# A change to a kernel

A Trainium2 kernel in raw Bass. Each change is traced through the code before it is run; then its result is given, and at the end why.

## The inputs

From the reference program:

~~~python
kernel_name = 'mk_xattn_ffn_d1_seqx_r8_a7a450'
~~~

The reference program's inputs, by name, type and shape:

~~~text
x: float32 [16, 128, 256]
ctx_1024: float32 [16, 128, 128]
L0_xattn_Wq: float32 [256, 2048]
L0_xattn_Wk: float32 [128, 2048]
L0_xattn_Wv: float32 [128, 2048]
L0_xattn_Wo: float32 [2048, 256]
L0_xattn_gq: float32 [128]
L0_xattn_gk: float32 [128]
L0_ffn_w_gate: float32 [1024, 256]
L0_ffn_w_up: float32 [1024, 256]
L0_ffn_w_down: float32 [256, 1024]
L0_ffn_ln_weight: float32 [1024]
~~~

## The kernel

This version passes the check below. Parts that the changes do not touch are left out, as marked.

~~~python
from contextlib import ExitStack
import concourse.bass as bass
from concourse import mybir
from concourse.alu_op_type import AluOpType as ALU
F32 = mybir.dt.float32
F16 = mybir.dt.float16
ACT = mybir.ActivationFunctionType
AX_X = mybir.AxisListType.X
P = 128
B, SQ, DM = 16, 128, 256
SKV, CD = 128, 128
H, D = 16, 128
INNER = H * D
FF = 1024
KT = DM // P
G, HG = 4, 4
GW = HG * D
NT = B * G
FJ = FF // P
ATT_EPS = 1e-5
LN_EPS = 1e-5
Q_EPS = 1e-5
RMS_EPS = 1e-6
TINY = 1e-15
ROUND = 12582912.0
TOP = 4096.0
H_SCALE = 256.0
Q_SHIFT = 2.0 ** -13
SQ_SHIFT = 2.0 ** -21
K_SCALE = 256.0
P_SCALE = 32768.0
O_SHIFT = 2.0 ** -15
TOP_A = 2.0 ** 15
SUM_SHIFT = 2.0 ** -3
AT_SSQ, AT_S, AT_X, AT_O, AT_E = 1, 3, 4, 6, 7
AT_T, AT_GU, AT_HT, AT_DN, AT_FO = 1, 2, 5, 6, 7
FFN_AT = NT + AT_X - AT_GU - 1
F_CHUNKS = 12
FW = 3 * KT * FF // F_CHUNKS
PREP_AT = NT - 2
ROOTS_ON, CENTER_ON = 1, 2
LN_FIRST = (PREP_AT - AT_E - 1) // G
XB = 4
W_CHUNKS = 6
A_AT = {3: (0, 4), 4: (4, 6), 5: (6, 8)}
TOT_AT = 2
SQ_AT = {0: (0, 2), 1: (2, 4), 2: (4, 6)}
STAT_AT = {1: (1, 2), 2: (2, 3), 3: (3, 4)}
ROOT_AT = {1: (1, 2), 3: (2, 4)}
APPLY_AT = {0: (2, 4), 2: (4, 8), 4: (8, 12), 6: (12, 16)}
LN_AT = {'first': (0, 1), 0: (1, 2), 2: (2, 3), 3: (3, 4), 4: (4, 5), 5: (5, 6), 6: (6, 8)}
C_AT = {2: (0, 1), 3: (1, 4)}
ABS_AT = {5: 0, 6: 1, 7: 2}
LN_BANK = (0, 1, 0, 0, 0, 0, 0, 1)
SLOTS = 4
def build_program(nc, xP, ctxP, ctxT, wqP, wk, wvP, woP, gq, gk, wgP, wuP, wdP, lnw, out):
    stack = ExitStack()
    with stack:
        def sb(name, shape, dt=F32):
            return stack.enter_context(nc.sbuf_tensor(name, shape, dt))
        def pb(name, shape, dt=F32):
            return stack.enter_context(nc.psum_tensor(name, shape, dt))
        def sem(name):
            return stack.enter_context(nc.semaphore(name))
# ... lines 65 to 85 left out
        qhl = sb("qhl", [P, 4, 2, GW], F16)
        phl = sb("phl", [P, 2, 2, GW], F16)
        pT = sb("pT", [P, 2, 2, GW], F16)
        ohl = sb("ohl", [P, 2, 2, GW], F16)
# ... lines 90 to 110 left out
        epsk = sb("epsk", [P, 2])
        mulq = sb("mulq", [P, 1])
        osc = sb("osc", [P, 1])
        tmp = sb("tmp", [P, 8])
        kjunk = sb("kjunk", [P, GW], F16)
        kss = sb("kss", [P, 2, HG])
        kqe = sb("kqe", [P, 2, 2 * HG])
        rkq = sb("rkq", [P, 4, 2 * HG])
        qsq = work[:, 2 * GW:4 * GW].rearrange("p (s n) -> p s n", s=2)
        smax_sb = sb("smax", [P, 2, HG])
        nbias = sb("nbias", [P, 2, HG])
        pe = work[:, 4 * GW:6 * GW].rearrange("p (s n) -> p s n", s=2)
        pn = work[:, 6 * GW:8 * GW].rearrange("p (s n) -> p s n", s=2)
        psm = sb("psm", [P, 2, HG])
        rinv = sb("rinv", [P, 2, HG])
        pss = sb("pss", [P, 2, HG])
        hf = work[:, 0:XB * DM].rearrange("p (s n) -> p s n", s=XB)
        junk0 = work[:, 6 * GW:8 * GW].bitcast(F16)
        junk1 = wvo[:, 0:2 * GW].bitcast(F16)
        def hf_of(b):
            return hf[:, b % XB, :]
        KQ = pb("KQ", [P, 2 * GW])
        SO = pb("SO", [P, 2 * GW])
        QB = KQ[:, GW:2 * GW]
        SB, OB = SO[:, 0:GW], SO[:, GW:2 * GW]
        TK = pb("TK", [P, 2 * GW], F16)
        EB = pb("EB", [P, 512])
        TM = pb("TM", [P, 2 * GW])
        TPf, MB = TM[:, 0:GW], TM[:, GW:2 * GW]
        TKf = TK[:, :].bitcast(F32)
        KB = (KQ[:, 0:GW], TKf)
        c_psum = TPf[:, 16:16 + 2 * HG].rearrange("p (s h) -> p s h", s=2)
        smax_ps = TPf[:, 0:2 * HG].rearrange("p (s h) -> p s h", s=2)
        def smax_of(b, s):
            return smax_sb[:, s, :] if isinstance(b, int) and b < 2 else smax_ps[:, s, :]
        A_banks = (OB, EB[:, :])
        LN_banks = (TPf, EB[:, :], OB, SB)
# ... lines 148 to 189 left out
        khi_ok = sem("khi_ok")
        klo_ok = sem("klo_ok")
        kT_in = [sem(f"kT_in{i}") for i in range(2)]
        root_ok = sem("root_ok")
        q_ps = sem("q_ps")
        qhi_ok = sem("qhi_ok")
        qlo_ok = sem("qlo_ok")
        qsq_ok = sem("qsq_ok")
        ssq_ps = sem("ssq_ps")
        qse_ok = sem("qse_ok")
        s_ps = sem("s_ps")
        smax_ok = sem("smax_ok")
        nb_ok = sem("nb_ok")
        exp_ok = sem("exp_ok")
        rinv_ok = sem("rinv_ok")
        pss_ok = sem("pss_ok")
        pn_ok = sem("pn_ok")
        phi_ok = sem("phi_ok")
        plo_ok = sem("plo_ok")
        pT_in = [sem(f"pT_in{i}") for i in range(2)]
        o_ps = sem("o_ps")
        ohi_ok = sem("ohi_ok")
        olo_ok = sem("olo_ok")
        e_ps = sem("e_ps")
        x1_ok = sem("x1_ok")
        absum = sb("absum", [P, 3])
        wmean = sb("wmean", [P, 3])
        cst_ok = sem("cst_ok")
        winv = sb("winv", [P, F_CHUNKS])
        wm127 = sb("wm127", [P, 3])
        rmse = sb("rmse", [P, 1])
# ... lines 221 to 237 left out
        def slots(ap, n):
            return ap.rearrange("p (s n) -> p s n", s=n)
# ... lines 240 to 285 left out
        def straight(step, lo, hi):
            for s in range(lo, hi):
                step(s // G, s % G)
        def steps(eng, fill, early, step, drain, ffn):
            straight(fill, 0, G)
            straight(early, G, 2 * G)
            with eng.Fori(2, 2 + F_CHUNKS) as b:
                for g in range(G):
                    step(b, g)
            straight(drain, G * (2 + F_CHUNKS), FFN_AT)
            for s in range(2 * G):
                if FFN_AT + s < NT + AT_E + 1:
                    drain((FFN_AT + s) // G, (FFN_AT + s) % G)
                ffn(s // G, s % G)
            with eng.Fori(2, B // G) as b:
# ... lines 301 to 303 left out
        def live(b, g, off, n=NT):
            return not isinstance(b, int) or 0 <= G * b + g - off < n
        def now(b, g):
            return G * b + g if isinstance(b, int) else -1
        def batch(b, g, off):
            return b + (g - off) // G
        def need(eng, s, b, g, off, back=0):
            k = g - off + 1 - back
            if isinstance(b, int):
                if G * b + k > 0:
                    eng.wait_ge(s, G * b + k)
            else:
                eng.wait_ge(s, b * G + k)
        def need_dma(eng, s, b, g, off, back=0):
            k = g - off - back
            if isinstance(b, int):
                if G * b + k >= 0:
                    eng.wait_ge(s, 16 * ((G * b + k) // 2 + 1))
            else:
                eng.wait_ge(s, b * (8 * G) + 16 * (k // 2 + 1))
        def pairs(matmul, out, left, right, start, stop):
            for n, (i, j) in enumerate(((0, 0), (0, 1), (1, 0))):
                last = matmul(out, lhsT=left(i), rhs=right(j), start=start and n == 0, stop=stop and n == 2)
            return last
        def heads(ap):
            return ap.rearrange("p (h n) -> p h n", h=HG)
        def spread(ap, n):
            return ap.rearrange("p (h a) -> p h a", a=1).to_broadcast([P, HG, n])
        def part(n, c):
            return lambda i: (wks[:, i, c] if n == "k" else wqs[:, i, :, c])
        def group_cols(g):
            return slice(g * GW, (g + 1) * GW)
        def c_cols(g):
            return lambda i: cTs[:, i, group_cols(g)]
        def k_split(g):
            return part("k", group_cols(g)), wk_f[:, group_cols(g)], 5 if g else 2
        def q_split(g):
            return part("q", group_cols(g)), wq_f[:, g, :, :], 4 if g else 0
        splits = [q_split(0), (c_cols(0), cT_f[:, group_cols(0)], 1), k_split(0)]
        for g in range(1, G):
# ... lines 344 to 346 left out
        HI_AT = {'start': (0, 3), 1: (3, 9), 2: (9, 11), 4: (11, 12)}
        LO_AT = {'start': (0, 1, 2), 0: (3, 4, 5, 6, 7), 1: (8,), 5: (9, 10), 6: (11,)}
        W_SPLIT, CT_SPLIT = 9, 12
        ln_parts = (slice(0, LN_FIRST), slice(LN_FIRST, B))
        @block.sync
        def _(sp):
            def x_load(i):
                c = slice(XB * i, XB * i + XB)
                sp.dma_start(xs[:, c, :], xP[:, c, :]).then_inc(x_in[i], 16)
# ... lines 356 to 367 left out
            def k_transpose(t):
                if 1 <= t <= NT:
                    k = t - 1
                    sp.wait_ge(klo_ok, k + 1)
                    if k >= 2:
                        sp.wait_ge(s_ps, k - 1)
                    sp.dma_start_transpose(kT[:, k % 2, :, :].rearrange("p a (h n) -> p (a h) n", h=HG),
                                           khl[:, k % 2, :, :].rearrange("p a n -> p (a n)")).then_inc(kT_in[k % 2], 16)
            for t in range(NT + 4):
# ... lines 377 to 387 left out
                if t >= 4:
# ... lines 389 to 392 left out
                    sp.dma_start_transpose(pT[:, k % 2, :, :].rearrange("p a (h n) -> p (a h) n", h=HG),
                                           phl[:, k % 2, :, :].rearrange("p a n -> p (a n)")).then_inc(pT_in[k % 2], 16)
                if t < NT - 1:
                    k_transpose(t)
# ... lines 397 to 402 left out
        def _(pool):
# ... lines 404 to 417 left out
            def roots(lo, hi):
                pool.wait_ge(stats, hi)
                c = slice(XB * lo, XB * hi)
                pool.tensor_tensor(rstd[:, c], rstd[:, c], negh[:, c], ALU.pow).then_inc(rstd_ok, 1)
            roots(0, 1)
            def c_low(i):
                c = slice(XB * i, XB * i + XB)
                pool.wait_ge(c_hi, i + 1)
                pool.tensor_tensor(cs[:, 1, c, :], c_f[:, c, :], cs[:, 0, c, :], ALU.subtract).then_inc(c_lo, 1)
            def ffn_roots(i):
                c = ln_parts[i]
                pool.wait_ge(f_va, i + 1)
                pool.tensor_tensor(fvar[:, c], fvar[:, c], negh[:, c], ALU.pow).then_inc(f_rs, 1)
            def ffn_roots_first(b, g):
                if now(b, g) == PREP_AT + ROOTS_ON:
                    ffn_roots(0)
            def roots_at(b, g):
                if now(b, g) in ROOT_AT:
                    roots(*ROOT_AT[now(b, g)])
            def A_root(b, g):
                if now(b, g) == TOT_AT:
                    pool.wait_ge(totA_ok, 1)
                    pool.tensor_tensor(nrmA[:, :], nrmA[:, :], negh[:, 0:2], ALU.pow).then_inc(nrmA_ok, 1)
            def p_scaled(b, g):
                if live(b, g, AT_X):
                    s = (g - AT_X) % 2
                    need(pool, rinv_ok, b, g, AT_X)
                    need(pool, plo_ok, b, g, AT_X, 2)
                    pool.tensor_tensor(heads(pn[:, s, :]), heads(pe[:, s, :]), spread(rinv[:, s, :], SKV),
                                       ALU.mult).then_inc(pn_ok, 1)
            def kq_roots(b, g):
                if live(b, g, 0, NT + 1):
                    if live(b, g, 0):
                        need(pool, kse_ok, b, g, 0)
                    need(pool, qse_ok, b, g, 1)
                    need(pool, klo_ok, b, g, 0, 4)
                    need(pool, exp_ok, b, g, 0, 5)
                    pool.tensor_tensor(rkq[:, g % 4, :], kqe[:, g % 2, :], negh[:, 0:2 * HG],
                                       ALU.pow).then_inc(root_ok, 1)
            def c_lows(b, g):
                for i in range(*C_AT.get(now(b, g), (0, 0))):
                    c_low(i)
            def p_low(b, g):
                if live(b, g, AT_X):
                    s = (g - AT_X) % 2
                    need(pool, phi_ok, b, g, AT_X)
                    need_dma(pool, pT_in[s], b, g, AT_X, 2)
                    pool.tensor_tensor(phl[:, s, 1, :], pn[:, s, :], phl[:, s, 0, :],
                                       ALU.subtract).then_inc(plo_ok, 1)
            def fill(b, g):
                A_root(b, g)
                c_lows(b, g)
                roots_at(b, g)
                kq_roots(b, g)
            def early(b, g):
                c_lows(b, g)
                roots_at(b, g)
                p_scaled(b, g)
                p_low(b, g)
                A_root(b, g)
                kq_roots(b, g)
            def step(b, g):
                p_scaled(b, g)
                kq_roots(b, g)
                p_low(b, g)
            def drain(b, g):
                ffn_roots_first(b, g)
                p_scaled(b, g)
                kq_roots(b, g)
                p_low(b, g)
# ... lines 488 to 520 left out
        def _(act):
# ... lines 522 to 524 left out
            def copy_scaled(o, i, s):
                return act.activation(o, i, ACT.Copy, scale=s)
            def ln_high(at):
                for i in range(*LN_AT.get(at, (0, 0))):
                    act.wait_ge(hT_ps, i + 1)
                    act.copy(hT[:, 0, :, 2 * i * SQ:(2 * i + 2) * SQ],
                             LN_banks[LN_BANK[i]].rearrange("p (k n) -> p k n", k=KT)).then_inc(hhi_ok, 1)
            def absolutes(i, s, src, o):
                act.wait_ge(s, 16)
                act.wait_ge(asum_ok, i)
                act.activation(junk0[:, 0:src.shape[1]], src, ACT.Abs, scale=SUM_SHIFT, accum_out=o).then_inc(asum_ok, 1)
# ... lines 536 to 539 left out
            def split(at):
                for dst, src, n in splits[slice(*HI_AT.get(at, (0, 0)))]:
                    if n > 3:
                        act.wait_ge(scl_ok, 2)
                    copy_scaled(dst(0), src, scl[:, n:n + 1]).then_inc(w_hi, 1)
            split("start")
            absolutes(2, wk_in[1], wk_f[:, GW:INNER], amax2[:, 1:2])
            def c_high(i):
                c = slice(XB * i, XB * i + XB)
                act.wait_ge(c_in, 16)
                copy_scaled(cs[:, 0, c, :], c_f[:, c, :], scl[:, 1:2])
                copy_scaled(c_f[:, c, :], c_f[:, c, :], scl[:, 1:2]).then_inc(c_hi, 1)
            def A_out(at):
                for i in range(*A_AT.get(at, (0, 0))):
                    act.wait_ge(A_ps, i + 1)
                    act.wait_ge(Ascl_ok, 1)
                    copy_scaled(As[:, 0, 2 * i:2 * i + 2, :], A_banks[i % 2].rearrange("p (h n) -> p h n", h=2),
                                sclA[:, 0:1]).then_inc(A_hi, 1)
            def ln_highs(b, g):
                if now(b, g) > 0:
                    ln_high(now(b, g) - 1)
            def c_highs(b, g):
                for i in range(*C_AT.get(now(b, g), (0, 0))):
                    c_high(i)
            def ffn_round(b, g):
                if not isinstance(b, int) and g == 0:
                    c = bass.ds((b - 2) * FW, FW)
                    act.wait_ge(wscl_ok, 1)
                    act.activation(stage[:, c], stage[:, c], ACT.Identity,
                                   scale=winv[:, bass.ds(b - 2, 1)], bias=roundc[:, 0:1]).then_inc(wr_ok, 1)
            def exponentials(b, g):
                if live(b, g, AT_X):
                    s = (g - AT_X) % 2
                    need(act, nb_ok, b, g, AT_X)
                    need(act, pn_ok, b, g, AT_X, 2)
                    for h in range(HG):
                        c = slice(h * SKV, (h + 1) * SKV)
                        ins = act.activation(pe[:, s, c], SB[:, c], ACT.Exp,
                                             scale=rkq[:, (g - AT_X + 1) % 4, HG + h:HG + h + 1],
                                             bias=nbias[:, s, h:h + 1], accum_out=psm[:, s, h:h + 1])
                    ins.then_inc(exp_ok, 1)
            def splits_at(b, g):
                split(now(b, g))
            def ffn_absolutes(b, g):
                if now(b, g) in ABS_AT:
                    i = ABS_AT[now(b, g)]
                    act.wait_ge(ffn_in, 48)
                    act.wait_ge(A_ps, H // 2)
                    act.wait_ge(wsum_ok, i)
                    act.activation(junk1, stage[:, i * 2048:(i + 1) * 2048], ACT.Abs,
                                   accum_out=absum[:, i:i + 1]).then_inc(wsum_ok, 1)
            def q_pieces(b, g):
                if live(b, g, 0):
                    s = g % 2
                    need(act, q_ps, b, g, 0)
                    need(act, ssq_ps, b, g, 0, 2)
                    act.activation(qsq[:, s, :], QB, ACT.Square, scale=SQ_SHIFT).then_inc(qsq_ok, 1)
                    need(act, s_ps, b, g, 0, 4)
                    if now(b, g) == 0:
                        act.wait_ge(scales_ok, 1)
                    copy_scaled(qhl[:, g, 0, :], QB, gcol[:, 0:1]).then_inc(qhi_ok, 1)
            def k_squares(b, g):
                if live(b, g, 0):
                    s = g % 2
                    need(act, k_ps, b, g, 0)
                    need(act, kse_ok, b, g, 0, 2)
                    need(act, ksq_ok, b, g, 0, 1)
                    for h in range(HG):
                        c = slice(h * D, (h + 1) * D)
                        ins = act.activation(kjunk[:, c], KB[s][:, c], ACT.Square, accum_out=kss[:, s, h:h + 1])
                    ins.then_inc(ksq_ok, 1)
            def A_outs(b, g):
                A_out(now(b, g))
            def o_high(b, g):
                if live(b, g, AT_O):
                    s = (g - AT_O) % 2
                    need(act, o_ps, b, g, AT_O)
                    need(act, e_ps, b, g, AT_O, 2)
                    act.activation(ohl[:, s, 0, :], OB, ACT.Copy, scale=O_SHIFT).then_inc(ohi_ok, 1)
            def fill(b, g):
                ffn_absolutes(b, g)
                splits_at(b, g)
                c_highs(b, g)
                q_pieces(b, g)
                ln_highs(b, g)
                k_squares(b, g)
                A_outs(b, g)
            def early(b, g):
                ln_highs(b, g)
                splits_at(b, g)
                exponentials(b, g)
                q_pieces(b, g)
                A_outs(b, g)
                ffn_absolutes(b, g)
                k_squares(b, g)
                c_highs(b, g)
                o_high(b, g)
            def step(b, g):
                ffn_round(b, g)
                exponentials(b, g)
                q_pieces(b, g)
                k_squares(b, g)
                o_high(b, g)
            def drain(b, g):
                exponentials(b, g)
                q_pieces(b, g)
                k_squares(b, g)
                o_high(b, g)
            def ffn(b, g):
                if now(b, g) == 0:
                    act.wait_ge(f_nm, 1)
                    act.wait_ge(q_ps, NT)
                if live(b, g, AT_HT + 1, B):
                    s = (g - AT_HT - 1) % 2
                    if now(b, g) == AT_HT + 1:
                        act.wait_ge(plo_ok, NT)
                    need(act, f_hT_ps, b, g, AT_HT + 1)
                    need(act, f_y, b, g, AT_HT + 1, 2)
                    act.activation(hqT[:, s, :, :], SO[:, :].rearrange("p (j n) -> p j n", j=FJ), ACT.Identity,
# ... lines 659 to 670 left out
                if live(b, g, 1, B):
# ... lines 672 to 674 left out
                    act.activation(fxr[:, s, :], fx[:, s, :], ACT.Identity, scale=xsc[:, r, :],
                                   bias=roundc[:, 0:1]).then_inc(f_xr, 1)
                if live(b, g, AT_GU, B):
                    r = (g - AT_GU) % SLOTS
                    s = (g - AT_GU) % 2
                    if now(b, g) == AT_GU + 1:
                        act.wait_ge(plo_ok, NT)
                    need(act, f_g, b, g, AT_GU)
                    need(act, f_hh, b, g, AT_GU, 2)
                    need(act, f_cg, b, g, AT_GU)
                    act.activation(sil[s], KQ[:, :], ACT.Silu, scale=xcg[:, r, 0:1]).then_inc(f_sil, 1)
                if live(b, g, AT_T, B):
# ... lines 687 to 695 left out
        def _(dve):
            count = [0]
            def link(ins):
                count[0] += 1
                ins.then_inc(chain, 1)
                dve.wait_ge(chain, count[0])
            def statistics(i):
                c = slice(XB * i, XB * i + XB)
                dve.wait_ge(x_in[i], 16)
                for b in range(c.start, c.stop):
                    ins = dve.bn_stats(st6[:, b, :], xs[:, b, :])
                link(ins)
                for b in range(c.start, c.stop):
                    ins = dve.bn_aggr(mv[:, b, :], st6[:, b, :])
                link(ins)
                dve.tensor_scalar(rstd[:, c], mv[:, c, 1], LN_EPS, H_SCALE ** -2, ALU.add,
                                  ALU.mult).then_inc(stats, 1)
            def layernorm(lo, hi):
                for b in range(lo, hi):
                    dve.wait_ge(rstd_ok, min(b // XB, 2) + 1)
                    if b >= XB:
                        dve.wait_ge(hT_ps, b // 2 - 1)
                    dve.tensor_scalar(hf_of(b), xs[:, b, :], mv[:, b, 0:1], rstd[:, b:b + 1],
                                      ALU.subtract, ALU.mult).then_inc(h_ok, 1)
            def amax_of(n, src):
                return dve.tensor_reduce(amax[:, n:n + 1], src, axis=AX_X, op=ALU.max, apply_absolute_value=True)
            def ln_low(lo, hi):
                for i in range(lo, hi):
                    dve.wait_ge(hhi_ok, i + 1)
                    c = slice(2 * i * SQ, (2 * i + 2) * SQ)
                    dve.tensor_tensor(hT[:, 1, :, c], LN_banks[LN_BANK[i]].rearrange("p (k n) -> p k n", k=KT),
                                      hT[:, 0, :, c], ALU.subtract).then_inc(hlo_ok, 1)
            def weight_max(g):
                dve.wait_ge(wq_in[g], 16)
                return dve.tensor_reduce(wmax[:, g:g + 1], wq_f[:, g, :, :].rearrange("p k n -> p (k n)"), axis=AX_X,
                                         op=ALU.max, apply_absolute_value=True)
            def eps_k(i, c):
                link(dve.tensor_scalar(epsk[:, i:i + 1], scl[:, 1:2], scl[:, c:c + 1], None, ALU.mult))
            def eps_k2(i):
                return dve.tensor_scalar(epsk[:, i:i + 1], epsk[:, i:i + 1], epsk[:, i:i + 1], D * Q_EPS, ALU.mult, ALU.mult)
            def eps_q(i, c):
                dve.tensor_scalar(epsq[:, i:i + 1], scl[:, c:c + 1], scl[:, c:c + 1], Q_EPS * 2.0 ** -19, ALU.mult, ALU.mult)
            def maxima(n, bank):
                link(dve.tensor_reduce(gmax[0:n, :], bank, axis=AX_X, op=ALU.max))
                dve.tensor_scalar(gdiag[0:n, 0:n], ident_f[0:n, 0:n], gmax[0:n, 0:1], None, ALU.mult).then_inc(gdiag_ok, 1)
            statistics(0)
            dve.wait_ge(g_in, 32)
# ... lines 743 to 749 left out
            dve.wait_ge(gmax_ps, 1)
            link(dve.tensor_scalar(tmp[:, 0:4], MB[:, 4:8], TINY, None, ALU.max))
            link(dve.reciprocal(tmp[:, 4:8], tmp[:, 0:4]))
            dve.tensor_scalar(scl[:, 0:4], tmp[:, 4:8], TOP, None, ALU.mult).then_inc(scl_ok, 1)
            dve.wait_ge(scl_ok, 1)
            eps_k(0, 2)
# ... lines 756 to 760 left out
            def split(at):
                for i in LO_AT.get(at, ()):
                    dst, src, n = splits[i]
                    dve.wait_ge(w_hi, i + 1)
                    dve.scalar_tensor_tensor(out=dst(1), in0=src, scalar=scl[:, n:n + 1], in1=dst(0),
                                             op0=ALU.mult, op1=ALU.subtract).then_inc(w_lo, 1)
# ... lines 767 to 773 left out
            dve.wait_ge(gmax_ps, 2)
            link(dve.tensor_scalar(tmp2[:, 0:2], MB[:, 8:10], TINY, None, ALU.max))
            link(dve.reciprocal(tmp2[:, 2:4], tmp2[:, 0:2]))
            dve.tensor_scalar(scl[:, 4:6], tmp2[:, 2:4], TOP, None, ALU.mult).then_inc(scl_ok, 1)
            dve.wait_ge(scl_ok, 2)
            eps_k(1, 5)
            eps_q(1, 4)
            link(eps_k2(1))
            def A_low(at):
                for i in range(*A_AT.get(at, (0, 0))):
                    dve.wait_ge(A_hi, i + 1)
                    dve.scalar_tensor_tensor(out=As[:, 1, 2 * i:2 * i + 2, :],
                                             in0=A_banks[i % 2].rearrange("p (h n) -> p h n", h=2),
                                             scalar=sclA[:, 0:1], in1=As[:, 0, 2 * i:2 * i + 2, :],
                                             op0=ALU.mult, op1=ALU.subtract).then_inc(A_lo, 1)
            def center(i):
                c = ln_parts[i]
                dve.wait_ge(f_rs, i + 1)
                dve.scalar_tensor_tensor(out=fnm[:, c], in0=mv[:, c, 0], scalar=-1.0, in1=fvar[:, c],
                                         op0=ALU.mult, op1=ALU.mult).then_inc(f_nm, 1)
            def variances(c):
                dve.wait_ge(f_st, c.stop)
                for t in range(c.start, c.stop):
                    ins = dve.bn_aggr(mv[:, t, :], st6[:, t, :])
                link(ins)
                dve.tensor_scalar(fvar[:, c], mv[:, c, 1], LN_EPS, None, ALU.add).then_inc(f_va, 1)
            def ln_lows(b, g):
                if now(b, g) > 0:
                    ln_low(*LN_AT.get(now(b, g) - 1, (0, 0)))
            def x1_stats(b, g):
                if (g - AT_E - 1) % G == G - 1 and live(b, g, AT_E + 1):
                    bb = batch(b, g, AT_E + 1)
                    dve.wait_ge(x1_ok, bb + 1)
                    dve.bn_stats(st6[:, bb, :], xs[:, bb, :]).then_inc(f_st, 1)
            def p_sums(b, g):
                if live(b, g, AT_X):
                    s = (g - AT_X) % 2
                    need(dve, exp_ok, b, g, AT_X)
                    need(dve, pn_ok, b, g, AT_X, 2)
                    if isinstance(b, int) and (b < 2 or now(b, g) >= FFN_AT + AT_GU):
                        dve.tensor_scalar(pss[:, s, :], psm[:, s, :], 1.0 / P_SCALE, None,
                                          ALU.mult).then_inc(pss_ok, 1)
                    else:
                        dve.tensor_tensor(pss[:, s, :], psm[:, s, :], c_psum[:, 0, :], ALU.mult).then_inc(pss_ok, 1)
            def layernorms(b, g):
                if now(b, g) in APPLY_AT:
                    layernorm(*APPLY_AT[now(b, g)])
            def q_norm(b, g):
                if live(b, g, AT_SSQ):
                    need(dve, ssq_ps, b, g, AT_SSQ)
                    need(dve, root_ok, b, g, AT_SSQ, 1)
                    e = min((g - AT_SSQ) % G, 1)
                    dve.tensor_scalar(kqe[:, g % 2, HG:2 * HG], MB[:, 0:HG], epsq[:, e:e + 1], mulq[:, 0:1],
                                      ALU.add, ALU.mult).then_inc(qse_ok, 1)
            def psum_consts(b, g):
                if now(b, g) == 7:
                    dve.wait_ge(hlo_ok, B // 2 - 1)
                    dve.memset(c_psum[:, 0, :], 1.0 / P_SCALE).then_inc(cst_ok, 1)
                    dve.memset(c_psum[:, 1, :], 2.0 ** -23).then_inc(cst_ok, 1)
                    dve.wait_ge(cst_ok, 2)
            def k_high(b, g):
                if live(b, g, 1):
                    s, r = (g - 1) % 2, (g - 1) % 4
                    need(dve, root_ok, b, g, 1)
                    need_dma(dve, kT_in[s], b, g, 1, 2)
                    dve.tensor_tensor(heads(khl[:, s, 0, :]), heads(KB[s]), spread(rkq[:, r, 0:HG], D),
                                      ALU.mult).then_inc(khi_ok, 1)
            def p_reciprocal(b, g):
                if live(b, g, AT_X):
                    s = (g - AT_X) % 2
                    need(dve, pss_ok, b, g, AT_X)
                    dve.reciprocal(rinv[:, s, :], pss[:, s, :]).then_inc(rinv_ok, 1)
            def center_first(b, g):
                if now(b, g) == PREP_AT + CENTER_ON:
                    center(0)
            def statistics_at(b, g):
                for i in range(*STAT_AT.get(now(b, g), (0, 0))):
                    statistics(i)
            def row_max(b, g):
                if live(b, g, AT_S):
                    s = (g - AT_S) % 2
                    need(dve, s_ps, b, g, AT_S)
                    dve.tensor_reduce(smax_of(b, s), heads(SB), axis=AX_X, op=ALU.max).then_inc(smax_ok, 1)
            def ffn_scales(b, g):
                if now(b, g) == 7:
                    dve.wait_ge(wgs_ok, 1)
                    dve.wait_ge(c_lo, B // XB)
                    link(dve.tensor_scalar(wmean[:, :], MB[:, 8:11], 1.0 / (DM * FF), 1e-5, ALU.mult, ALU.max))
                    dve.tensor_scalar(wm127[:, 0:2], wmean[:, 0:2], 1.0, None, ALU.mult)
                    dve.tensor_scalar(wm127[:, 2:3], wmean[:, 2:3], 1.0 / 127, None, ALU.mult).then_inc(wm_ok, 1)
                    n = F_CHUNKS // 3
                    dve.reciprocal(winv[:, :].rearrange("p (w n) -> p w n", n=n),
                                   wmean[:, :].rearrange("p (w a) -> p w a", a=1).to_broadcast([P, 3, n])
                                   ).then_inc(wscl_ok, 1)
            def q_low(b, g):
                if live(b, g, 0):
                    s = g % 2
                    need(dve, qhi_ok, b, g, 0)
                    dve.scalar_tensor_tensor(out=qhl[:, g, 1, :], in0=QB, scalar=gcol[:, 0:1],
                                             in1=qhl[:, g, 0, :], op0=ALU.mult,
                                             op1=ALU.subtract).then_inc(qlo_ok, 1)
            def k_norm(b, g):
                if live(b, g, 0):
                    s = g % 2
                    need(dve, ksq_ok, b, g, 0)
                    need(dve, root_ok, b, g, 0, 2)
                    if isinstance(b, int) and b < 2:
                        dve.tensor_scalar(kqe[:, s, 0:HG], kss[:, s, :], epsk[:, min(g, 1):min(g, 1) + 1], 2.0 ** -23,
                                          ALU.add, ALU.mult).then_inc(kse_ok, 1)
                    else:
                        dve.scalar_tensor_tensor(out=kqe[:, s, 0:HG], in0=kss[:, s, :],
                                                 scalar=epsk[:, min(g, 1):min(g, 1) + 1],
                                                 in1=c_psum[:, 1, :], op0=ALU.add, op1=ALU.mult).then_inc(kse_ok, 1)
            def biases(b, g):
                if live(b, g, AT_S):
                    s, r = (g - AT_S) % 2, (g - AT_S + 1) % 4
                    need(dve, smax_ok, b, g, AT_S)
                    need(dve, root_ok, b, g, AT_S, -1)
                    need(dve, exp_ok, b, g, AT_S, 2)
                    dve.scalar_tensor_tensor(out=nbias[:, s, :], in0=smax_of(b, s), scalar=-1.0,
                                             in1=rkq[:, r, HG:2 * HG], op0=ALU.mult, op1=ALU.mult).then_inc(nb_ok, 1)
            def splits_at(b, g):
                split(now(b, g))
            def gram_trace(b, g):
                if now(b, g) == TOT_AT:
                    dve.wait_ge(gram_ps, 6)
                    diag = SB[:, 2 * P:4 * P].rearrange("p (s n) -> p s n", s=2)
                    dve.tensor_tensor(diag, SB[:, 0:2 * P].rearrange("p (s n) -> p s n", s=2),
                                      ident_f[:, :].rearrange("p (a n) -> p a n", a=1).to_broadcast([P, 2, P]),
                                      ALU.mult).then_inc(gram_ok, 1)
                    dve.wait_ge(gram_ok, 1)
                    dve.tensor_reduce(ssA[:, :], diag, axis=AX_X, op=ALU.add).then_inc(sumA_ok, 1)
            def A_total_in(b, g):
                if now(b, g) == TOT_AT:
                    dve.wait_ge(totA_ps, 1)
                    dve.tensor_scalar(nrmA[:, :], MB[:, 4:6], TINY ** 2, None, ALU.max).then_inc(totA_ok, 1)
            def A_scale(b, g):
                if now(b, g) == TOT_AT:
                    dve.wait_ge(nrmA_ok, 1)
                    link(dve.tensor_scalar(sclA[:, :], nrmA[:, 0:1], nrmA[:, 1:2], TOP_A, ALU.mult, ALU.mult))
                    link(dve.tensor_scalar(osc[:, :], scl[:, 1:2], sclA[:, :], P_SCALE * O_SHIFT,
                                           ALU.mult, ALU.mult))
                    dve.reciprocal(osc[:, :], osc[:, :]).then_inc(Ascl_ok, 1)
            def variances_first(b, g):
                if now(b, g) == PREP_AT:
                    variances(ln_parts[0])
            def A_lows(b, g):
                A_low(now(b, g))
            def k_low(b, g):
                if live(b, g, 1):
                    s, r = (g - 1) % 2, (g - 1) % 4
                    need(dve, khi_ok, b, g, 1)
                    for h in range(HG):
                        c = slice(h * D, (h + 1) * D)
                        ins = dve.scalar_tensor_tensor(out=khl[:, s, 1, c], in0=KB[s][:, c],
                                                       scalar=rkq[:, r, h:h + 1], in1=khl[:, s, 0, c],
                                                       op0=ALU.mult, op1=ALU.subtract)
                    ins.then_inc(klo_ok, 1)
            def ffn_ternary(b, g):
                if not isinstance(b, int) and g == 3:
                    c = bass.ds((b - 2) * FW, FW)
                    dve.wait_ge(wcl_ok, b - 1)
                    dve.tensor_scalar(tern[:, c], stage[:, c], 1.0, None, ALU.min).then_inc(wc_ok, 1)
            def ffn_clamp(b, g):
                if not isinstance(b, int) and g == 2:
                    c = bass.ds((b - 2) * FW, FW)
                    dve.wait_ge(wr_ok, b - 1)
                    dve.tensor_scalar(stage[:, c], stage[:, c], -ROUND, -1.0, ALU.add, ALU.max).then_inc(wcl_ok, 1)
            def residual(b, g):
                if (g - AT_E) % G == G - 1 and live(b, g, AT_E):
                    bb = batch(b, g, AT_E)
                    need(dve, e_ps, b, g, AT_E)
                    dve.scalar_tensor_tensor(out=xs[:, bb, :], in0=EB[:, 0:DM], scalar=osc[:, 0:1],
                                             in1=xs[:, bb, :], op0=ALU.mult, op1=ALU.add).then_inc(x1_ok, 1)
            def p_high(b, g):
                if live(b, g, AT_X):
                    s = (g - AT_X) % 2
                    need(dve, pn_ok, b, g, AT_X)
                    need_dma(dve, pT_in[s], b, g, AT_X, 2)
                    dve.tensor_copy(phl[:, s, 0, :], pn[:, s, :]).then_inc(phi_ok, 1)
            def o_low(b, g):
                if live(b, g, AT_O):
                    s = (g - AT_O) % 2
                    need(dve, ohi_ok, b, g, AT_O)
                    dve.scalar_tensor_tensor(out=ohl[:, s, 1, :], in0=OB, scalar=O_SHIFT,
                                             in1=ohl[:, s, 0, :], op0=ALU.mult,
                                             op1=ALU.subtract).then_inc(olo_ok, 1)
# ... lines 961 to 965 left out
                row_max(b, g)
                A_lows(b, g)
                q_norm(b, g)
                gram_trace(b, g)
                biases(b, g)
                k_high(b, g)
                k_norm(b, g)
                A_total_in(b, g)
                k_low(b, g)
                A_scale(b, g)
                splits_at(b, g)
            def early(b, g):
                q_norm(b, g)
                x1_stats(b, g)
                A_total_in(b, g)
                p_sums(b, g)
                layernorms(b, g)
                p_reciprocal(b, g)
                A_scale(b, g)
                splits_at(b, g)
                ln_lows(b, g)
                statistics_at(b, g)
                q_low(b, g)
                row_max(b, g)
                psum_consts(b, g)
                biases(b, g)
                k_high(b, g)
                A_lows(b, g)
                residual(b, g)
                ffn_scales(b, g)
                p_high(b, g)
                k_norm(b, g)
                o_low(b, g)
                k_low(b, g)
                gram_trace(b, g)
            def step(b, g):
                x1_stats(b, g)
                p_sums(b, g)
                q_norm(b, g)
                k_high(b, g)
                p_reciprocal(b, g)
                row_max(b, g)
                q_low(b, g)
                k_norm(b, g)
                biases(b, g)
                k_low(b, g)
                ffn_ternary(b, g)
                ffn_clamp(b, g)
                residual(b, g)
                p_high(b, g)
                o_low(b, g)
            def drain(b, g):
                x1_stats(b, g)
                p_sums(b, g)
                q_norm(b, g)
                k_high(b, g)
                p_reciprocal(b, g)
                center_first(b, g)
                row_max(b, g)
                q_low(b, g)
                k_norm(b, g)
                biases(b, g)
                variances_first(b, g)
                k_low(b, g)
                residual(b, g)
                p_high(b, g)
                o_low(b, g)
            def ffn(b, g):
                if live(b, g, 4, B):
                    s, r = (g - 4) % 2, (g - 4) % SLOTS
                    need(dve, f_hw, b, g, 4)
                    dve.tensor_reduce(ham[:, r, :], hw[:, s, :], axis=AX_X, op=ALU.max,
                                      apply_absolute_value=True).then_inc(f_hm, 1)
                if live(b, g, AT_FO, B):
                    s, r, t = (g - AT_FO) % 2, (g - AT_FO) % SLOTS, b * G + g - AT_FO
                    need(dve, f_y, b, g, AT_FO)
                    need(dve, f_cd, b, g, AT_FO)
                    if not isinstance(b, int) or t >= 2:
                        dve.wait_ge(stored[s], (t - s) * 8)
                    dve.scalar_tensor_tensor(out=fo[:, s, :], in0=EB[:, 0:DM], scalar=hcd[:, r, :],
# ... lines 1046 to 1060 left out
                if live(b, g, 4, B):
                    r = (g - 4) % SLOTS
                    need(dve, f_hc, b, g, 4)
                    dve.reciprocal(hin[:, r, :], hcl[:, r, :]).then_inc(f_hi, 1)
                if live(b, g, 0, B):
                    r = g % SLOTS
# ... lines 1067 to 1082 left out
                if live(b, g, 0, B):
                    r = g % SLOTS
                    need(dve, f_xc, b, g, 0)
                    need(dve, f_xr, b, g, 0, 4)
                    dve.reciprocal(xsc[:, r, :], xcl[:, r, :]).then_inc(f_sx, 1)
                if live(b, g, AT_GU, B):
                    s, r = (g - AT_GU) % 2, (g - AT_GU) % SLOTS
                    need(dve, f_sil, b, g, AT_GU)
                    need(dve, f_gu, b, g, AT_GU)
                    need(dve, f_sq, b, g, AT_GU, 2)
                    need(dve, f_hw, b, g, AT_GU, 2)
                    dve.scalar_tensor_tensor(out=hh[:, s, :], in0=TM[:, :], scalar=xcg[:, r, 1:2], in1=sil[s],
                                             op0=ALU.mult, op1=ALU.mult).then_inc(f_hh, 1)
            steps(dve, fill, early, step, drain, ffn)
        @block.tensor
        def _(te):
            def wvo_product(i):
                for j in range(2):
                    ins = te.matmul(A_banks[i % 2][:, j * DM:(j + 1) * DM], lhsT=wvT_f[:, 2 * i + j, :],
                                    rhs=wo_f[:, 2 * i + j, :], start=True, stop=True)
                ins.then_inc(A_ps, 1)
            def grams(at):
                for i in range(*SQ_AT.get(at, (0, 0))):
                    te.wait_ge(wvo_in[0 if i >= 2 else 1], 16)
                    m = slice(0, CD) if i < 2 else slice(P * (i % 2), P * (i % 2) + P)
                    src, lo = (wvT_f, 8 * i) if i < 2 else (wo_f, 8 * (i // 2 - 1))
                    o = SB[:, 0:P] if i < 2 else SB[:, P:2 * P]
                    for h in range(lo, lo + 8):
                        ins = te.matmul(o, lhsT=src[:, h, m], rhs=src[:, h, m],
                                        start=h == 0 and i in (0, 2), stop=h == H - 1 and i in (1, 5))
                    ins.then_inc(gram_ps, 1)
            te.wait_ge(consts, 9)
# ... lines 1115 to 1151 left out
            def second_maxima(b, g):
                if now(b, g) == 0:
                    te.wait_ge(amax2_ok, 1)
                    te.wait_ge(asum_ok, 3)
                    te.transpose(MB[0:2, P:2 * P], amax2[:, :], ident_f[:, :]).then_inc(gT_ps, 1)
                    te.wait_ge(gdiag_ok, 2)
                    te.matmul(MB[:, 8:10], lhsT=ones_f[0:2, :], rhs=gdiag[0:2, 0:2], start=True,
                              stop=True).then_inc(gmax_ps, 1)
            def A_products(b, g):
                for i in range(*A_AT.get(now(b, g), (0, 0))):
                    if i == 0:
                        te.wait_ge(hlo_ok, 2)
                    if i >= 2:
                        te.wait_ge(A_lo, i - 1)
                    wvo_product(i)
# ... lines 1167 to 1181 left out
            def k_product(b, g):
                if live(b, g, 0):
                    tok = bass.ds(b * SKV, SKV)
                    need(te, klo_ok, b, g, 0, 2)
                    if now(b, g) == 0:
                        te.wait_ge(w_lo, 3)
                    if now(b, g) in range(1, G):
                        te.wait_ge(w_lo, 3 + 2 * g)
                    pairs(te.matmul, KB[g % 2], lambda i: cTs[:, i, tok],
                          lambda j: wks[:, j, g * GW:(g + 1) * GW], True, True).then_inc(k_ps, 1)
# ... lines 1192 to 1204 left out
            def ffn_sums(b, g):
                if now(b, g) == 2 * G - 1:
                    te.wait_ge(wsum_ok, 3)
                    te.wait_ge(qse_ok, 2 * G - 1)
                    te.matmul(MB[:, 8:11], lhsT=ones_f[:, :], rhs=absum[:, :], start=True, stop=True).then_inc(wgs_ok, 1)
            def output(b, g):
                if live(b, g, AT_O):
                    s, bb = (g - AT_O) % 2, batch(b, g, AT_O)
                    if now(b, g) == AT_O:
                        te.wait_ge(c_lo, 1)
                        te.wait_ge(A_lo, H // 2)
                    if now(b, g) == 2 * G - 1:
                        te.wait_ge(c_lo, B // XB)
                    need_dma(te, pT_in[s], b, g, AT_O)
                    need(te, olo_ok, b, g, AT_O, 1)
                    pairs(te.matmul, OB, lambda i: cs[:, i, bb, :], lambda j: pT[:, s, j, :],
                          True, True).then_inc(o_ps, 1)
            def ln_transposed(b, g):
                ln_transposes(now(b, g) if now(b, g) >= 0 else None)
            def grams_at(b, g):
                grams(now(b, g))
            def A_total(b, g):
                if now(b, g) == TOT_AT:
                    te.wait_ge(sumA_ok, 1)
                    te.wait_ge(qse_ok, TOT_AT)
                    te.matmul(MB[:, 4:6], lhsT=ones_f[:, :], rhs=ssA[:, :], start=True, stop=True).then_inc(totA_ps, 1)
                    for s in wvo_in:
                        te.wait_ge(s, 16)
# ... lines 1233 to 1248 left out
            def fill(b, g):
                q_product(b, g)
                scores(b, g)
                second_maxima(b, g)
                q_sums(b, g)
                k_product(b, g)
                A_products(b, g)
                grams_at(b, g)
                A_total(b, g)
                ln_transposed(b, g)
# ... lines 1259 to 1271 left out
            def step(b, g):
                q_product(b, g)
                q_sums(b, g)
                k_product(b, g)
                scores(b, g)
                output(b, g)
                e_product(b, g)
            def drain(b, g):
                q_product(b, g)
                q_sums(b, g)
                k_product(b, g)
                scores(b, g)
                output(b, g)
                e_product(b, g)
            def ffn_product(banks, w, s):
                for i in range(2):
                    for k in range(KT):
                        ins = te.matmul(banks[:, i * 512:(i + 1) * 512], lhsT=fxT[:, s, k, :],
                                        rhs=w[:, k, i * 512:(i + 1) * 512], start=k == 0, stop=k == KT - 1)
                return ins
# ... lines 1292 to 1337 left out
_OUT = (B, SQ, DM)
def kernel(x, ctx_1024, L0_xattn_Wq, L0_xattn_Wk, L0_xattn_Wv, L0_xattn_Wo, L0_xattn_gq, L0_xattn_gk,
# ... lines 1340 to 1361 left out
    args = [nc.dram_tensor(k, v.shape, mybir.dt.from_np(v.dtype), kind="ExternalInput").ap()
            for k, v in arrays.items()]
    args.append(nc.dram_tensor("out_0", _OUT, F32, kind="ExternalOutput").ap())
# ... lines 1365 to 1368 left out
~~~

## The check

Each version is built for the chip and then run in the instruction-level simulator with its race detector on. The run must end, and the outputs must be finite and agree with the reference within bounds. A version can fail by a data race, a semaphore race, a deadlock, NaN or inf, wrong values, a read of memory that it has not written, or a refusal by the build. The simulator fills memory that was never written with NaN and refuses most reads of bytes that still belong to an earlier tile.

## Change 1, to the kernel above

~~~diff
--- before.py
+++ after.py
@@ -123,7 +123,6 @@
         pn = work[:, 6 * GW:8 * GW].rearrange("p (s n) -> p s n", s=2)
         psm = sb("psm", [P, 2, HG])
         rinv = sb("rinv", [P, 2, HG])
-        pss = sb("pss", [P, 2, HG])
         hf = work[:, 0:XB * DM].rearrange("p (s n) -> p s n", s=XB)
         junk0 = work[:, 6 * GW:8 * GW].bitcast(F16)
         junk1 = wvo[:, 0:2 * GW].bitcast(F16)
@@ -202,7 +201,6 @@
         nb_ok = sem("nb_ok")
         exp_ok = sem("exp_ok")
         rinv_ok = sem("rinv_ok")
-        pss_ok = sem("pss_ok")
         pn_ok = sem("pn_ok")
         phi_ok = sem("phi_ok")
         plo_ok = sem("plo_ok")
@@ -441,10 +439,14 @@
             def p_scaled(b, g):
                 if live(b, g, AT_X):
                     s = (g - AT_X) % 2
+                    need(pool, exp_ok, b, g, AT_X)
+                    need(pool, pn_ok, b, g, AT_X, 2)
+                    pool.tensor_scalar(rinv[:, s, :], psm[:, s, :], 1.0 / P_SCALE, None,
+                                       ALU.mult).then_inc(rinv_ok, 1)
                     need(pool, rinv_ok, b, g, AT_X)
                     need(pool, plo_ok, b, g, AT_X, 2)
                     pool.tensor_tensor(heads(pn[:, s, :]), heads(pe[:, s, :]), spread(rinv[:, s, :], SKV),
-                                       ALU.mult).then_inc(pn_ok, 1)
+                                       ALU.divide).then_inc(pn_ok, 1)
             def kq_roots(b, g):
                 if live(b, g, 0, NT + 1):
                     if live(b, g, 0):
@@ -805,16 +807,6 @@
                     bb = batch(b, g, AT_E + 1)
                     dve.wait_ge(x1_ok, bb + 1)
                     dve.bn_stats(st6[:, bb, :], xs[:, bb, :]).then_inc(f_st, 1)
-            def p_sums(b, g):
-                if live(b, g, AT_X):
-                    s = (g - AT_X) % 2
-                    need(dve, exp_ok, b, g, AT_X)
-                    need(dve, pn_ok, b, g, AT_X, 2)
-                    if isinstance(b, int) and (b < 2 or now(b, g) >= FFN_AT + AT_GU):
-                        dve.tensor_scalar(pss[:, s, :], psm[:, s, :], 1.0 / P_SCALE, None,
-                                          ALU.mult).then_inc(pss_ok, 1)
-                    else:
-                        dve.tensor_tensor(pss[:, s, :], psm[:, s, :], c_psum[:, 0, :], ALU.mult).then_inc(pss_ok, 1)
             def layernorms(b, g):
                 if now(b, g) in APPLY_AT:
                     layernorm(*APPLY_AT[now(b, g)])
@@ -838,11 +830,6 @@
                     need_dma(dve, kT_in[s], b, g, 1, 2)
                     dve.tensor_tensor(heads(khl[:, s, 0, :]), heads(KB[s]), spread(rkq[:, r, 0:HG], D),
                                       ALU.mult).then_inc(khi_ok, 1)
-            def p_reciprocal(b, g):
-                if live(b, g, AT_X):
-                    s = (g - AT_X) % 2
-                    need(dve, pss_ok, b, g, AT_X)
-                    dve.reciprocal(rinv[:, s, :], pss[:, s, :]).then_inc(rinv_ok, 1)
             def center_first(b, g):
                 if now(b, g) == PREP_AT + CENTER_ON:
                     center(0)
@@ -978,9 +965,7 @@
                 q_norm(b, g)
                 x1_stats(b, g)
                 A_total_in(b, g)
-                p_sums(b, g)
                 layernorms(b, g)
-                p_reciprocal(b, g)
                 A_scale(b, g)
                 splits_at(b, g)
                 ln_lows(b, g)
@@ -1000,10 +985,8 @@
                 gram_trace(b, g)
             def step(b, g):
                 x1_stats(b, g)
-                p_sums(b, g)
                 q_norm(b, g)
                 k_high(b, g)
-                p_reciprocal(b, g)
                 row_max(b, g)
                 q_low(b, g)
                 k_norm(b, g)
@@ -1016,10 +999,8 @@
                 o_low(b, g)
             def drain(b, g):
                 x1_stats(b, g)
-                p_sums(b, g)
                 q_norm(b, g)
                 k_high(b, g)
-                p_reciprocal(b, g)
                 center_first(b, g)
                 row_max(b, g)
                 q_low(b, g)
~~~

### Trace

1. Hunks in order.
   - `pss` [P, 2, HG] and `pss_ok` are deleted.
   - Pool's `p_scaled` gains waits on `exp_ok` and on `pn_ok` (back 2), plus a `tensor_scalar` from `psm[:, s, :]` into `rinv[:, s, :]` with +1 on `rinv_ok`. Its large op changes from `ALU.mult` to `ALU.divide`.
   - Vector's `p_sums` is deleted. It waited on `exp_ok` and `pn_ok` and read `psm` and, in the loop and in the drain up to slot 66, `c_psum[:, 0, :]` in PSUM.
   - Vector's `p_reciprocal` is deleted. It waited on `pss_ok`, wrote `rinv` and incremented `rinv_ok`.
   - The calls to both are deleted from Vector's `early`, `step` and `drain`.

2. Names. No printed line still reads `pss` or `pss_ok`. `rinv` and `rinv_ok` keep their declarations, and `psm` is SBUF. Partly unseen lines cannot be searched for the deleted names. SBUF only shrinks.

3. Legality of the new operands. GpSimd cannot touch PSUM, as the Trainium skill's PSUM page states. `psm`, `rinv`, `pe` and `pn` are all SBUF (`pe` and `pn` are views of `work`), and the `c_psum` operand, which would have been illegal there, was not carried over. The constant is the immediate `1.0 / P_SCALE`, as in the old branch for `b < 2`. The divide has the shapes of the old multiply, [P, 4, 128] with `spread` broadcasting `rinv`. The Trainium skill does not say whether this engine takes `divide`; the printed code already gives it `ALU.pow` in `tensor_tensor`, a harder operation. This stays a small builder risk.

4. Values. Before: rinv = 1/(psm/32768), pn = pe·rinv. Now: rinv = psm/32768, pn = pe/rinv. Both are 32768·pe/psm. Each `pe` is one term of the positive sum in `psm`, so pn is at most about 32768, below fp16's 65504 when `p_high` copies it to F16. The row maximum contributes about 1 to the sum, so the divisor is about 2^-15 or more: no zero and no inf. The scale is unchanged for `O_SHIFT` and `osc`.

5. Semaphore counts for k = 4b+g−4. At slot 4 (k=0), `need(pool, exp_ok, ...)` asks 1; `pn_ok` back 2 asks −1 and is skipped; the new op raises `rinv_ok` to 1; `need(pool, rinv_ok, ...)` asks 1. At slot 5 the values are 2, none, 2. At slot 6, k=2: `exp_ok`≥3, `pn_ok`≥1, `rinv_ok`≥3. In the loop with b=7, g=1, k=25: 26, 24, 26, the register form giving `b * G + k` = 28+(1−4+1) = 26. Last, slot 67, k=63: 64, 62, 64. One increment per trip on each, `exp_ok` from ScalarE and the other two from Pool, so no wait can be met by a different increment.

6. Could the divide read `rinv` before it lands? The skill's GPSIMD page warns that consecutive Pool instructions are no barrier between Q7 cores. Here `need(pool, rinv_ok, b, g, AT_X)` stands between them, and the increment is attached to the producer.

7. Could Pool overwrite `rinv[:, s]` while the divide of k−2 still reads it? The added `need(pool, pn_ok, b, g, AT_X, 2)` demands k−1 increments, which includes the divide of k−2. WAR closes.

8. Could ScalarE overwrite `psm[:, s]` while Pool reads it? `exponentials` waits `need(act, pn_ok, b, g, AT_X, 2)`. The divide of k−2 increments `pn_ok` only after its wait on `rinv_ok`, which follows the completed read of `psm` for k−2. The same wait covers `pe`. In the other direction, `exp_ok` sits on the last of the four activations, and the skill calls ScalarE's queue strict FIFO, so all four `psm` columns and `pe` quarters are written.

9. Waits on other engines that Vector loses: at slot t, `exp_ok`≥t−3 and `pn_ok`≥t−5. What leaned on them? `biases` writes `nbias[:, s]`, read by the exponentials of k−2; it has its own `need(dve, exp_ok, b, g, AT_S, 2)`. `p_high` writes `phl[:, s, 0]` and waits on `pn_ok` for k itself and on `pT_in[s]`; p_low's read of two trips before is also behind that DMA, since the DMA reads phl's low half.

10. `row_max` reads SB at slot t after `s_ps`≥t−2. Could it share the bank with ScalarE's exponentials of k=t−4, now that Vector does not wait for them first? SB is a single bank, so the scores of t−3 must follow those exponentials; the wait inside `scores` is left out. Could that ordering have come through Vector instead? The printed `k_product` waits `klo_ok`≥t−1, from Vector's slot t−1, where the removed wait had shown only `exp_ok`≥t−4. That would not have protected SB for k=t−4, so `scores` in the old code must have had another source, and the tensor queue is not edited.

11. `smax_of` for k overwrites the slot read by `biases` of k−2, both on Vector. At slot t−1, `p_high` waited `pn_ok`≥t−4, which follows exponentials t−5, which waited for the bias of t−5 = k−2. That bias has therefore completed.

12. Pool's `rkq[:, g % 4]`: the overwrite at slot t hits entry t−4. `klo_ok` back 4 gives k_low of t−4; `exp_ok` back 5 gives exponentials of t−5, the reader of `(g - AT_X + 1) % 4`. Both lines are untouched. `kqe` halves are protected by `root_ok` waits in `q_norm` and `k_norm`, also untouched.

13. Deadlock? Pool at slot t now waits for exponentials t−4, which the old path waited for through `p_sums`. Those need `nb_ok` of t−4, from `biases` at Vector's slot t−1, which asks `root_ok`≥t−2, given by `kq_roots` at slot t−3. Pool order gains no later dependency, and Vector has fewer waits. In `early`, `p_scaled` precedes `A_root`, which acts only at slot 2, before `early` begins.

14. `junk0` shares bytes with `pn`. The `junk0` activations precede the exponentials on ScalarE, and Pool writes `pn` after `exp_ok`.

15. PSUM tail: `c_psum[:, 0, :]` is still memset at slot 7 but no longer read, and `cst_ok` still reaches 2; `k_norm` reads only row 1. Near the FFN, `p_sums` reads of TM vanish, which removes accesses. The last TM users before it are `row_max` and `biases` at slot 66; ScalarE's printed `plo_ok`≥NT still implies every divide and exponential done. The FFN tensor waits are left out.

16. Weighing. Nothing printed leads to a failure. The riskiest access is Pool's read of `psm` and in-place reuse of `rinv` two trips apart; it is closed by the added `exp_ok` and `pn_ok` waits and by the wait on `rinv_ok`. What remains is whether the builder accepts `divide` on this engine, and hidden waits in omitted lines. The forecast is a pass.

Verdict before the run: it passes the check (chance of passing: 84 in 100).

### Result

The version was refused by the build.

~~~text
AssertionError: tensor_tensor on nc.gpsimd: divide with in0 dt.float32, in1 dt.float32 and out dt.float32 has no Pool-engine datapath: with a floating-point out the Pool engine runs only pow, or add, subtract and mult on floating-point inputs (neuron-cc: NCC_IBIR766 "the Pool engine only supports pow/add/subtract/mult for float TensorTensor", or NCC_IXCG966 / NCC_IXCG083 when in0 is a 32- or 64-bit integer); use nc.vector.tensor_tensor
  line 289, in steps: straight(early, G, 2 * G)
  line 286, in straight: step(s // G, s % G)
  line 477, in early: p_scaled(b, g)
  line 448, in p_scaled: pool.tensor_tensor(heads(pn[:, s, :]), heads(pe[:, s, :]), spread(rinv[:, s, :], SKV),
~~~

## Trying a fix

The builder refuses `tensor_tensor` on the Pool engine with `divide`, two float32 inputs and a float32 output; it names pow, add, subtract and mult as the float operations available. The traceback reaches line 448, in `p_scaled`, at the first `early` slot. Change 1 set this off by replacing `ALU.mult` with `ALU.divide`. Step 3 of the trace named this as a builder risk, but the accepted `ALU.pow` did not carry over to divide. The added `tensor_scalar` on line 444 onward had already been accepted. A repair must supply 32768/psm on Pool with an available operation, then multiply `pe` by it. Raising the scaled sum to the power -1 in `rinv` does this: (psm/32768)^-1. It needs an exponent tile of -1, and a completion wait between scaling and power, and between power and multiply. The large operation alone uses divide, and Vector's reciprocal stays removed.

~~~diff
--- before.py
+++ after.py
@@ -124,4 +124,5 @@
         psm = sb("psm", [P, 2, HG])
         rinv = sb("rinv", [P, 2, HG])
+        neg1 = sb("neg1", [P, HG])
         hf = work[:, 0:XB * DM].rearrange("p (s n) -> p s n", s=XB)
         junk0 = work[:, 6 * GW:8 * GW].bitcast(F16)
@@ -202,4 +203,6 @@
         exp_ok = sem("exp_ok")
         rinv_ok = sem("rinv_ok")
+        rpow_ok = sem("rpow_ok")
+        neg1_ok = sem("neg1_ok")
         pn_ok = sem("pn_ok")
         phi_ok = sem("phi_ok")
@@ -419,4 +422,6 @@
                 pool.tensor_tensor(rstd[:, c], rstd[:, c], negh[:, c], ALU.pow).then_inc(rstd_ok, 1)
             roots(0, 1)
+            pool.memset(neg1[:, :], -1.0).then_inc(neg1_ok, 1)
+            pool.wait_ge(neg1_ok, 1)
             def c_low(i):
                 c = slice(XB * i, XB * i + XB)
@@ -445,7 +450,9 @@
                                        ALU.mult).then_inc(rinv_ok, 1)
                     need(pool, rinv_ok, b, g, AT_X)
+                    pool.tensor_tensor(rinv[:, s, :], rinv[:, s, :], neg1[:, :], ALU.pow).then_inc(rpow_ok, 1)
+                    need(pool, rpow_ok, b, g, AT_X)
                     need(pool, plo_ok, b, g, AT_X, 2)
                     pool.tensor_tensor(heads(pn[:, s, :]), heads(pe[:, s, :]), spread(rinv[:, s, :], SKV),
-                                       ALU.divide).then_inc(pn_ok, 1)
+                                       ALU.mult).then_inc(pn_ok, 1)
             def kq_roots(b, g):
                 if live(b, g, 0, NT + 1):
~~~

Pool now uses only mult and pow on float tensors, both already built in printed Pool code. `rinv_ok` and `rpow_ok` each rise once per trip, so `need` asks k+1 of both, 64 at the last. `pn_ok` back 2 still protects `rinv`. The new tile takes less than the removed `pss`; semaphores rise by one over the passing kernel. Remaining risks are pow rounding and a dependency in left-out lines on Vector's removed waits. A pass is likely. Chance of passing: 84 in 100.

The patched version passed the check.

The run confirms that the build accepts the reciprocal as `ALU.pow` and that the values and order hold in simulation; the patched version was not run on a chip. It cures the fault and keeps the normalisation on Pool. It gives up the single divide for a power, a multiply and a wait, and adds an exponent tile that is set once. "Pool now uses only mult and pow" is true of `p_scaled` but not of Pool as a whole: `p_low` and `c_low` use `ALU.subtract`. "A repair must supply 32768/psm on Pool" is too strict: that keeps the aim of the change, but the message itself points to `nc.vector.tensor_tensor`, and the passing kernel took the reciprocal on Vector.

## Why change 1 failed

The deciding rule comes from the build message alone: a floating-point `tensor_tensor` on Pool has a short list of operations, and the quotient is outside it whatever the waits, shapes and values are. Before the change the same instruction multiplied, and Vector supplied the quotient through `dve.reciprocal(rinv[:, s, :], pss[:, s, :])`.

The trace in hindsight. Step 3 went wrong. It leaned on "the printed code already gives it `ALU.pow` in `tensor_tensor`, a harder operation". That an engine has one operation does not show that it has another.

The printed code held a hint. All the Pool `tensor_tensor` calls printed before the change use `ALU.pow`, `ALU.subtract` or `ALU.mult`, and the passing code placed the reciprocal on Vector although its consumer was on Pool. Neither proves the ban, but `divide` was new to the printed Pool code and deserved more weight than "a small builder risk" in step 3; step 16 did keep it as an open question.

Step 5's counts stand: for b=7, g=1, 28+(1−4+1) is 26. The refused build did not test the ordering steps. The patched version keeps the removal of Vector's `p_sums` and `p_reciprocal` and passes, which agrees with steps 9 to 13, though its added power and wait make Pool's sequence a slightly different one.

To carry over. When a change gives a GpSimd `tensor_tensor` a new ALU operation on floating-point data, check that operation against the engine's own list (pow, add, subtract, mult, as the message states). Another operation already running there, such as pow, is no evidence for divide. A quotient can be rebuilt from listed operations, as a power of -1 followed by a multiply.
